# A change to a kernel

A Trainium2 kernel in Tile for eight cores. Each change is traced through the code before it is run; then its result is given, and at the end why.

## The inputs

From the reference program:

~~~python
kernel_name = 'mk_macaron_d2_jaxref_r8_b801ec'
~~~

The reference program's inputs, by name, type and shape, before any split over the cores:

~~~text
L0_attn_x: bfloat16 [1, 1024, 256]
L0_attn_Wq: bfloat16 [256, 256]
L0_attn_Wk: bfloat16 [64, 256]
L0_attn_Wv: bfloat16 [64, 256]
L0_attn_Wo: bfloat16 [256, 256]
L0_ffn_w_gate: bfloat16 [256, 8]
L0_ffn_w1: bfloat16 [8, 256, 512]
L0_ffn_w3: bfloat16 [8, 256, 512]
L0_ffn_w2: bfloat16 [8, 512, 256]
L1_attn_in_proj_w: bfloat16 [10272, 256]
L1_attn_conv_w: bfloat16 [6144, 1, 4]
L1_attn_conv_b: bfloat16 [6144]
L1_attn_dt_bias: bfloat16 [32]
L1_attn_A_log: bfloat16 [32]
L1_attn_D: bfloat16 [32]
L1_attn_norm_w: bfloat16 [4096]
L1_attn_out_proj_w: bfloat16 [256, 4096]
L1_ffn_w_gate: bfloat16 [256, 1024]
L1_ffn_w_up: bfloat16 [256, 1024]
L1_ffn_w_down: bfloat16 [1024, 256]
~~~

## The kernel

This version passes the check below.

~~~python
import numpy as np
import ml_dtypes
import concourse.bass as bass
from concourse import mybir
F32 = mybir.dt.float32
BF = mybir.dt.bfloat16
I32 = mybir.dt.int32
AF = mybir.ActivationFunctionType
OP = mybir.AluOpType
AX = mybir.AxisListType
ET = mybir.EngineType
GROUPS = [list(range(8))]
def input_shard_spec():
    return {}
def _tables():
    half = 4
    inv = 1.0 / (10000.0 ** (np.arange(half, dtype=np.float32) / np.float32(half)))
    ang = np.arange(1024, dtype=np.float32)[:, None] * inv[None, :].astype(np.float32)
    c, s = np.cos(ang), np.sin(ang)
    cs = np.concatenate([c, c, -s, s], axis=1).astype(np.float32)
    cs = cs.reshape(2, 8, 64, 16).transpose(1, 0, 2, 3).reshape(8, 128, 16)
    return np.ascontiguousarray(cs)
def kernel(tc, ins, outs):
    nc = tc.nc
    V, S, PE, GP, SY = nc.vector, nc.scalar, nc.tensor, nc.gpsimd, nc.sync
    out = outs[0]
    pid = nc.sync.partition_id()
    cs_d = nc.inline_tensor(_tables(), name="rope_tab")
    tri_np = np.triu(np.ones((128, 128), np.float32))
    id_d = nc.inline_tensor(np.eye(128, dtype=np.float32), name="ident_tab")
    tri_d = nc.inline_tensor(tri_np, name="tri_tab")
    low8 = np.broadcast_to(np.tril(np.ones((8, 8), np.float32), -1).reshape(1, 64), (128, 64))
    low8_d = nc.inline_tensor(np.ascontiguousarray(low8), name="low8_tab")
    hm = np.zeros((8, 128, 8), np.float32)
    for r in range(8):
        hm[r, :, (r // 4) * 4:(r // 4) * 4 + 4] = 1.0 / 512.0
    hm_d = nc.inline_tensor(hm, name="half_tab")
    from contextlib import ExitStack
    es = ExitStack()
    cp = es.enter_context(tc.tile_pool(name="const", bufs=1))
    wp = es.enter_context(tc.tile_pool(name="work", bufs=2))
    def T(shape, dt, name):
        return cp.tile(list(shape), dt, name=name)
    xs = T([128, 256], F32, "xs")
    xb = T([128, 256], BF, "xb")
    for hf in range(2):
        SY.dma_start(out=xb[hf * 64:hf * 64 + 64, :],
                     in_=ins["L0_attn_x"][0, bass.ds(pid * 64 + hf * 512, 64), :])
    identf = T([128, 128], F32, "identf")
    SY.dma_start(out=identf[:], in_=id_d[:, :])
    wgn = T([128, 2, 8], BF, "wgn")
    SY.dma_start(out=wgn[:], in_=ins["L0_ffn_w_gate"].rearrange("(k p) e -> p k e", p=128))
    low8t = T([128, 64], F32, "low8t")
    SY.dma_start(out=low8t[:], in_=low8_d[:, :])
    ms = ExitStack()
    mop = ms.enter_context(tc.tile_pool(name="moew", bufs=1))
    w1 = [mop.tile([128, 2, 512], BF, name=f"w1_{e}") for e in range(8)]
    w3 = [mop.tile([128, 2, 512], BF, name=f"w3_{e}") for e in range(8)]
    w2 = [mop.tile([128, 4, 256], BF, name=f"w2_{e}") for e in range(8)]
    def load_expert(e):
        SY.dma_start(out=w1[e][:], in_=ins["L0_ffn_w1"][e].rearrange("(k p) i -> p k i", p=128))
        SY.dma_start(out=w3[e][:], in_=ins["L0_ffn_w3"][e].rearrange("(k p) i -> p k i", p=128))
        SY.dma_start(out=w2[e][:], in_=ins["L0_ffn_w2"][e].rearrange("(m p) h -> p m h", p=128))
    for e in range(3):
        load_expert(e)
    wq_n = mop.tile([128, 2, 256], BF, name="wq_n")
    SY.dma_start(out=wq_n[:], in_=ins["L0_attn_Wq"].rearrange("(o p) e -> p o e", p=128))
    wkv_n = mop.tile([128, 256], BF, name="wkv_n")
    SY.dma_start(out=wkv_n[0:64, :], in_=ins["L0_attn_Wk"][:, :])
    SY.dma_start(out=wkv_n[64:128, :], in_=ins["L0_attn_Wv"][:, :])
    wo_n = mop.tile([128, 2, 256], BF, name="wo_n")
    SY.dma_start(out=wo_n[:], in_=ins["L0_attn_Wo"].rearrange("(o p) e -> p o e", p=128))
    cst = T([128, 16], F32, "cst")
    SY.dma_start(out=cst[:], in_=cs_d[bass.ds(pid, 1), :, :].rearrange("a p f -> (a p) f"))
    for e in range(3, 8):
        load_expert(e)
    fwg = T([128, 2, 1024], BF, "fwg")
    fwu = T([128, 2, 1024], BF, "fwu")
    fwd = T([128, 2, 4, 256], BF, "fwd")
    SY.dma_start(out=fwg[:], in_=ins["L1_ffn_w_gate"].rearrange("(k p) i -> p k i", p=128))
    SY.dma_start(out=fwu[:], in_=ins["L1_ffn_w_up"].rearrange("(k p) i -> p k i", p=128))
    SY.dma_start(out=fwd[:], in_=ins["L1_ffn_w_down"].rearrange("(b p j) h -> p b j h", b=2, j=4))
    tri = T([128, 128], F32, "tri")
    SY.dma_start(out=tri[:], in_=tri_d[:, :])
    ipw = ins["L1_attn_in_proj_w"]
    win_n = T([128, 10, 256], BF, "win_n")
    ipb = ipw[0:10240, :].rearrange("(m r p) e -> r p m e", r=8, p=128)
    SY.dma_start(out=win_n[:], in_=ipb[bass.ds(pid, 1)].rearrange("a p m e -> (a p) m e"))
    wdt_n = T([4, 256], BF, "wdt_n")
    dtb = ipw[10240:10272, :].rearrange("(i r) e -> r i e", r=8)
    SY.dma_start(out=wdt_n[:], in_=dtb[bass.ds(pid, 1)].rearrange("a i e -> (a i) e"))
    cw_n = T([128, 6, 4], BF, "cw_n")
    SY.dma_start(out=cw_n[:], in_=ins["L1_attn_conv_w"].rearrange("(m r p) o k -> r p m (o k)", r=8, p=128)
                 [bass.ds(pid, 1)].rearrange("a p m k -> (a p) m k"))
    cb_n = T([128, 6], BF, "cb_n")
    with nc.allow_non_contiguous_dma(reason="small"):
        SY.dma_start(out=cb_n[:], in_=ins["L1_attn_conv_b"].rearrange("(m r p) -> r p m", r=8, p=128)
                     [bass.ds(pid, 1)].rearrange("a p m -> (a p) m"))
        nw_n = T([128, 4], BF, "nw_n")
        SY.dma_start(out=nw_n[:], in_=ins["L1_attn_norm_w"].rearrange("(m r p) -> r p m", r=8, p=128)
                     [bass.ds(pid, 1)].rearrange("a p m -> (a p) m"))
        hv_n = T([128, 3, 4], BF, "hv_n")
        for n, key in enumerate(["L1_attn_dt_bias", "L1_attn_A_log", "L1_attn_D"]):
            SY.dma_start(out=hv_n[:, n, :], in_=ins[key].rearrange("(i r) -> r i", r=8)
                         [bass.ds(pid, 1)].to_broadcast([128, 4]))
    wou_n = T([128, 2, 4, 128], BF, "wou_n")
    opb = ins["L1_attn_out_proj_w"].rearrange("(o q) (i r p) -> r q o i p", q=128, r=8, p=128)
    for o in range(2):
        SY.dma_start(out=wou_n[:, o, :, :], in_=opb[bass.ds(pid, 1), :, o].rearrange("a q i p -> (a q) i p"))
    hmt = T([128, 8], F32, "hmt")
    SY.dma_start(out=hmt[:], in_=hm_d[bass.ds(pid, 1), :, :].rearrange("a p f -> (a p) f"))
    V.tensor_copy(out=xs[:], in_=xb[:])
    identb = T([128, 128], BF, "identb")
    V.tensor_copy(out=identb[:], in_=identf[:])
    wgf = T([128, 2, 8], F32, "wgf")
    V.tensor_copy(out=wgf[:], in_=wgn[:])
    nhalf = T([128, 1], F32, "nhalf")
    GP.memset(nhalf[:], -0.5)
    def rsqrt(v, n, tag):
        y = wp.tile([128, n], F32, name=f"rs_y_{tag}", tag=f"rs_y{n}")
        t = wp.tile([128, n], F32, name=f"rs_t_{tag}", tag=f"rs_t{n}")
        V.tensor_scalar(out=y[:].bitcast(I32), in0=v.bitcast(I32), scalar1=1, scalar2=None,
                        op0=OP.arith_shift_right)
        V.tensor_scalar(out=y[:].bitcast(I32), in0=y[:].bitcast(I32), scalar1=-1.0,
                        scalar2=float(0x5F3759DF), op0=OP.mult, op1=OP.add)
        for _ in range(2):
            V.tensor_tensor(out=t[:], in0=y[:], in1=y[:], op=OP.mult)
            V.scalar_tensor_tensor(out=t[:], in0=t[:], scalar=-0.5, in1=v, op0=OP.mult, op1=OP.mult)
            V.scalar_tensor_tensor(out=y[:], in0=t[:], scalar=1.5, in1=y[:], op0=OP.add, op1=OP.mult)
        return y
    def layernorm(x, tag):
        st = wp.tile([128, 6], F32, name=f"st_{tag}", tag="st")
        mv = wp.tile([128, 2], F32, name=f"mv_{tag}", tag="mv")
        ve = wp.tile([128, 1], F32, name=f"ve_{tag}", tag="ve")
        r = wp.tile([128, 1], F32, name=f"rs_{tag}", tag="rstd")
        V.bn_stats(out=st[:], in_=x)
        V.bn_aggr(out=mv[:], in_=st[:])
        V.tensor_scalar(out=ve[:], in0=mv[:, 1:2], scalar1=1e-5, scalar2=None, op0=OP.add)
        GP.tensor_tensor(out=r[:], in0=ve[:], in1=nhalf[:], op=OP.pow)
        xn = wp.tile([128, 256], F32, name=f"xn_{tag}", tag="xn")
        V.tensor_scalar(out=xn[:], in0=x, scalar1=mv[:, 0:1], scalar2=r[:], op0=OP.subtract, op1=OP.mult)
        return xn
    def ln_T(x, psp, tag, want_f32=False, want_lo=False):
        xn = layernorm(x, tag)
        tp = psp.tile([128, 2, 128], F32, name=f"lnT_{tag}", tag="misc")
        for k in range(2):
            PE.transpose(tp[:, k, :], xn[:, k * 128:(k + 1) * 128], identf[:])
        xT = wp.tile([128, 2, 128], BF, name=f"xT_{tag}", tag="xT")
        V.tensor_copy(out=xT[:], in_=tp[:])
        if want_lo:
            xTl = wp.tile([128, 2, 128], BF, name=f"xTl_{tag}", tag="xTl")
            V.tensor_tensor(out=xTl[:], in0=tp[:], in1=xT[:], op=OP.subtract)
            return xT, xTl
        if not want_f32:
            return xT, None
        xTf = wp.tile([128, 2, 128], F32, name=f"xTf_{tag}", tag="xTf")
        S.copy(out=xTf[:], in_=tp[:])
        return xT, xTf
    wqkvT = mop.tile([128, 2, 384], BF, name="wqkvT")
    woT = mop.tile([128, 2, 256], BF, name="woT")
    def prep_att(psw):
        for k in range(2):
            t = psw.tile([128, 3, 128], BF, name=f"wqk{k}", tag="misc")
            for o in range(2):
                PE.transpose(t[:, o, :], wq_n[:, o, k * 128:(k + 1) * 128], identb[:])
            PE.transpose(t[:, 2, :], wkv_n[:, k * 128:(k + 1) * 128], identb[:])
            V.tensor_copy(out=wqkvT[:, k, :], in_=t[:].rearrange("p a b -> p (a b)"))
        t = psw.tile([128, 2, 2, 128], BF, name="wot", tag="misc")
        for k in range(2):
            for o in range(2):
                PE.transpose(t[:, k, o, :], wo_n[:, o, k * 128:(k + 1) * 128], identb[:])
        V.tensor_copy(out=woT[:], in_=t[:].rearrange("p k a b -> p k (a b)"))
    def moe(x_in, tag, extra=None):
        x_out = T([128, 256], F32, f"xmoe_{tag}")
        with tc.psum_pool(name=f"ps_moe{tag}", bufs=2, reuse_waits="tile") as psp:
            xT, xTf = ln_T(x_in, psp, f"moe{tag}", True)
            lg = psp.tile([128, 8], F32, name=f"lg{tag}", tag="misc")
            for k in range(2):
                PE.matmul(lg[:], lhsT=xTf[:, k, :], rhs=wgf[:, k, :], start=k == 0, stop=k == 1)
            th = wp.tile([128, 8], F32, name=f"th{tag}", tag="r8a")
            S.activation(out=th[:], in_=lg[:], func=AF.Tanh, scale=1.0 / 30.0)
            nm = wp.tile([128, 1], F32, name=f"nm{tag}", tag="r1a")
            V.tensor_reduce(out=nm[:], in_=th[:], axis=AX.X, op=OP.max)
            V.tensor_scalar(out=nm[:], in0=nm[:], scalar1=-30.0, scalar2=None, op0=OP.mult)
            ex = wp.tile([128, 8], F32, name=f"ex{tag}", tag="r8b")
            sm = wp.tile([128, 1], F32, name=f"sm{tag}", tag="r1b")
            S.activation(out=ex[:], in_=th[:], func=AF.Exp, scale=30.0, bias=nm[:], accum_out=sm[:])
            gt = wp.tile([128, 8, 8], F32, name=f"gt{tag}", tag="r64a")
            eq = wp.tile([128, 8, 8], F32, name=f"eq{tag}", tag="r64b")
            ej = ex[:].unsqueeze(1).to_broadcast([128, 8, 8])
            ei = ex[:].unsqueeze(2).to_broadcast([128, 8, 8])
            V.tensor_tensor(out=gt[:], in0=ej, in1=ei, op=OP.is_gt)
            V.tensor_tensor(out=eq[:], in0=ej, in1=ei, op=OP.is_equal)
            V.tensor_tensor(out=eq[:], in0=eq[:], in1=low8t[:].rearrange("p (a b) -> p a b", a=8), op=OP.mult)
            V.tensor_tensor(out=gt[:], in0=gt[:], in1=eq[:], op=OP.add)
            rk = wp.tile([128, 8], F32, name=f"rk{tag}", tag="r8c")
            V.tensor_reduce(out=rk[:], in_=gt[:], axis=AX.X, op=OP.add)
            ri = wp.tile([128, 1], F32, name=f"ri{tag}", tag="r1c")
            V.reciprocal(out=ri[:], in_=sm[:])
            V.tensor_scalar(out=rk[:], in0=rk[:], scalar1=1.5, scalar2=0.5, op0=OP.is_lt, op1=OP.mult)
            wt = wp.tile([128, 8], F32, name=f"wt{tag}", tag="r8d")
            V.scalar_tensor_tensor(out=wt[:], in0=ex[:], scalar=ri[:], in1=rk[:], op0=OP.mult, op1=OP.mult)
            for e in range(8):
                h1 = psp.tile([128, 4, 128], F32, name=f"h1_{tag}{e}", tag="h1")
                h3 = psp.tile([128, 4, 128], F32, name=f"h3_{tag}{e}", tag="h3")
                for (h, w) in ((h1, w1[e]), (h3, w3[e])):
                    for m in range(4):
                        for k in range(2):
                            PE.matmul(h[:, m, :], lhsT=w[:, k, m * 128:(m + 1) * 128], rhs=xT[:, k, :],
                                      start=k == 0, stop=k == 1)
                sg = wp.tile([128, 4, 128], F32, name=f"sg{tag}{e}", tag="sg")
                S.activation(out=sg[:], in_=h1[:], func=AF.Silu)
                hT = wp.tile([128, 4, 128], BF, name=f"hT{tag}{e}", tag="hT")
                V.tensor_tensor(out=hT[:], in0=sg[:], in1=h3[:], op=OP.mult)
                if extra is not None and e == 5:
                    extra(psp)
                o = psp.tile([128, 256], F32, name=f"o{tag}{e}", tag="o")
                for m in range(4):
                    PE.matmul(o[:], lhsT=hT[:, m, :], rhs=w2[e][:, m, :], start=m == 0, stop=m == 3)
                V.scalar_tensor_tensor(out=x_out[:], in0=o[:], scalar=wt[:, e:e + 1],
                                       in1=x_in if e == 0 else x_out[:], op0=OP.mult, op1=OP.add)
        return x_out
    winT = T([128, 2, 10, 128], BF, "winT")
    wdtT = T([128, 2, 4], BF, "wdtT")
    woutT = T([128, 4, 256], BF, "woutT")
    dg = T([128, 6, 4, 128], BF, "dg")
    dD = T([128, 4, 128], BF, "dD")
    hvf = T([128, 3, 4], F32, "hvf")
    cwf = T([128, 6, 4], F32, "cwf")
    cbf = T([128, 6], F32, "cbf")
    nwf = T([128, 4], F32, "nwf")
    trib = T([128, 128], BF, "trib")
    tris = T([128, 128], BF, "tris")
    nA = T([128, 4], F32, "nA")
    def prep_mamba_pool():
        GP.tensor_copy(out=hvf[:], in_=hv_n[:])
        GP.tensor_copy(out=cwf[:], in_=cw_n[:])
        GP.tensor_copy(out=cbf[:], in_=cb_n[:])
        GP.tensor_copy(out=nwf[:], in_=nw_n[:])
        GP.tensor_copy(out=trib[:], in_=tri[:])
        GP.tensor_tensor(out=tris[:], in0=ones32[:], in1=tri[:], op=OP.subtract)
        for m in range(6):
            for k in range(4):
                GP.tensor_scalar(out=dg[:, m, k, :], in0=identb[:], scalar1=cwf[:, m, k:k + 1], scalar2=1.0,
                                 op0=OP.mult, op1=OP.mult)
        for i in range(4):
            GP.tensor_scalar(out=dD[:, i, :], in0=identb[:], scalar1=hvf[:, 2, i:i + 1], scalar2=1.0,
                             op0=OP.mult, op1=OP.mult)
    def prep_mamba(psw):
        for m0 in range(0, 10, 2):
            t = psw.tile([128, 2, 2, 128], BF, name=f"wint{m0}", tag="misc")
            for k in range(2):
                for m in range(2):
                    PE.transpose(t[:, k, m, :], win_n[:, m0 + m, k * 128:(k + 1) * 128], identb[:])
            S.copy(out=winT[:, :, m0:m0 + 2, :], in_=t[:])
        t = psw.tile([128, 2, 4], BF, name="wdtt", tag="misc")
        for k in range(2):
            PE.transpose(t[:, k, :], wdt_n[:, k * 128:(k + 1) * 128], identb[0:4, 0:4])
        S.copy(out=wdtT[:], in_=t[:])
        for i in range(4):
            t = psw.tile([128, 2, 128], BF, name=f"wout{i}", tag="misc")
            for o in range(2):
                PE.transpose(t[:, o, :], wou_n[:, o, i, :], identb[:])
            S.activation(out=woutT[:, i, :], in_=t[:].rearrange("p a b -> p (a b)"), func=AF.Copy,
                         scale=nwf[:, i:i + 1])
    def ffn(x_in, tag, extra=None):
        x_out = T([128, 256], F32, f"xffn_{tag}")
        with tc.psum_pool(name=f"ps_ffn{tag}", bufs=2, reuse_waits="tile") as psp:
            xT, _ = ln_T(x_in, psp, f"ffn{tag}")
            o = psp.tile([128, 256], F32, name=f"fo{tag}", tag="o")
            hs_l = []
            for b in range(2):
                g = psp.tile([128, 4, 128], F32, name=f"fg{tag}{b}", tag="h1")
                u = psp.tile([128, 4, 128], F32, name=f"fu{tag}{b}", tag="h3")
                for (h, w) in ((g, fwg), (u, fwu)):
                    for j in range(4):
                        for k in range(2):
                            PE.matmul(h[:, j, :], lhsT=w[:, k, bass.DynSlice(b * 512 + j, 128, 4)],
                                      rhs=xT[:, k, :], start=k == 0, stop=k == 1)
                sg = wp.tile([128, 4, 128], F32, name=f"fsg{tag}{b}", tag="sg")
                S.activation(out=sg[:], in_=g[:], func=AF.Silu)
                h = wp.tile([128, 4, 128], F32, name=f"fh{tag}{b}", tag="fh")
                V.tensor_tensor(out=h[:], in0=sg[:], in1=u[:], op=OP.mult)
                a = wp.tile([128, 4, 128], F32, name=f"fa{tag}{b}", tag="fa")
                S.activation(out=a[:], in_=h[:], func=AF.Abs)
                av = a[:].rearrange("p (q t) f -> p q t f", t=2)
                mx = wp.tile([128, 2, 128], F32, name=f"fmx{tag}{b}", tag="fmx")
                mn = wp.tile([128, 2, 128], F32, name=f"fmn{tag}{b}", tag="fmn")
                G = wp.tile([128, 2, 2, 128], BF, name=f"fG{tag}{b}", tag="fG")
                V.tensor_tensor(out=mx[:], in0=av[:, :, 0, :], in1=av[:, :, 1, :], op=OP.max)
                V.tensor_tensor(out=mn[:], in0=av[:, :, 0, :], in1=av[:, :, 1, :], op=OP.min)
                V.tensor_tensor(out=G[:, :, 0, :], in0=av[:, :, 0, :], in1=av[:, :, 1, :], op=OP.is_ge)
                V.tensor_scalar(out=G[:, :, 1, :], in0=G[:, :, 0, :], scalar1=-1.0, scalar2=1.0, op0=OP.mult, op1=OP.add)
                CD = wp.tile([128, 3, 128], BF, name=f"fCD{tag}{b}", tag="fCD")
                V.tensor_tensor(out=CD[:, 0, :], in0=mn[:, 0, :], in1=mx[:, 1, :], op=OP.is_ge)
                V.tensor_tensor(out=CD[:, 1, :], in0=mn[:, 1, :], in1=mx[:, 0, :], op=OP.is_gt)
                V.tensor_copy(out=CD[:, 2, :], in_=CD[:, 0, :])
                for q in range(2):
                    V.tensor_tensor(out=G[:, q], in0=G[:, q],
                                    in1=CD[:, q + 1, :].unsqueeze(1).to_broadcast([128, 2, 128]), op=OP.subtract)
                    V.tensor_tensor(out=G[:, q], in0=G[:, q],
                                    in1=CD[:, q, :].unsqueeze(1).to_broadcast([128, 2, 128]), op=OP.max)
                hs = wp.tile([128, 4, 128], BF, name=f"fhs{tag}{b}", tag="fhs")
                V.tensor_tensor(out=hs[:], in0=h[:], in1=G[:].rearrange("p q t f -> p (q t) f"), op=OP.mult)
                hs_l.append(hs)
            if extra is not None:
                extra(psp)
            for b in range(2):
                for j in range(4):
                    PE.matmul(o[:], lhsT=hs_l[b][:, j, :], rhs=fwd[:, b, j, :], start=b == 0 and j == 0,
                              stop=b == 1 and j == 3)
            V.scalar_tensor_tensor(out=x_out[:], in0=o[:], scalar=0.5, in1=x_in, op0=OP.mult, op1=OP.add)
        return x_out
    x1 = moe(xs[:], "a", prep_att)
    x2 = T([128, 256], F32, "x2")
    kvm = mop.tile([128, 384], BF, name="kvm")
    kva = mop.tile([128, 8, 384], BF, name="kva")
    kp = mop.tile([128, 8, 32], BF, name="kp")
    qp = mop.tile([128, 2, 4, 4, 32], BF, name="qp")
    GP.memset(kp[:], 0.0)
    GP.memset(kp[:, :, 24:25], 1.0)
    GP.memset(qp[:], 0.0)
    GP.memset(kvm[:, 256:384], 1.0)
    onesb = T([128, 128], BF, "onesb")
    GP.memset(onesb[:], 1.0)
    zerob = T([128, 128], BF, "zerob")
    GP.memset(zerob[:], 0.0)
    ones32 = T([128, 128], F32, "ones32")
    GP.memset(ones32[:], 1.0)
    qT = mop.tile([128, 2, 4, 128], BF, name="qT")
    SC = 8.0 ** -0.5
    with tc.psum_pool(name="ps_qkv", bufs=1, reuse_waits="tile") as psp:
        xT, xTl = ln_T(x1[:], psp, "att", want_lo=True)
        qkv = psp.tile([128, 384], F32, name="qkv")
        for i, xx in enumerate((xT, xTl)):
            for k in range(2):
                PE.matmul(qkv[:], lhsT=xx[:, k, :], rhs=wqkvT[:, k, :], start=i + k == 0, stop=i + k == 2)
        rr = mop.tile([128, 40, 8], F32, name="rr")
        r2 = mop.tile([128, 40, 8], F32, name="r2")
        qk3 = qkv[:, 0:320].rearrange("p (h d) -> p h d", d=8)
        def rope(lo, hi):
            n = hi - lo
            V.tensor_tensor(out=rr[:, lo:hi, :], in0=qk3[:, lo:hi, :],
                            in1=cst[:, 0:8].unsqueeze(1).to_broadcast([128, n, 8]), op=OP.mult)
            V.tensor_tensor(out=r2[:, lo:hi, 0:4], in0=qk3[:, lo:hi, 4:8],
                            in1=cst[:, 8:12].unsqueeze(1).to_broadcast([128, n, 4]), op=OP.mult)
            V.tensor_tensor(out=r2[:, lo:hi, 4:8], in0=qk3[:, lo:hi, 0:4],
                            in1=cst[:, 12:16].unsqueeze(1).to_broadcast([128, n, 4]), op=OP.mult)
            V.tensor_tensor(out=rr[:, lo:hi, :], in0=rr[:, lo:hi, :], in1=r2[:, lo:hi, :], op=OP.add)
        rope(32, 40)
        kr = rr[:, 32:40, :]
        V.tensor_copy(out=kp[:, :, 0:8], in_=kr)
        V.tensor_copy(out=kp[:, :, 8:16], in_=kr)
        V.tensor_tensor(out=kp[:, :, 16:24], in0=kr, in1=kp[:, :, 0:8], op=OP.subtract)
        ktp = psp.tile([128, 2, 128], BF, name="ktp")
        for s in range(2):
            PE.transpose(ktp[:, s, :], kp[:, s * 4:(s + 1) * 4, :].rearrange("p j d -> p (j d)"), identb[:])
        S.copy(out=kvm[:, 256:384].rearrange("p (h d) -> p h d", d=16)[:, :, 0:8],
               in_=qkv[:, 320:384].rearrange("p (h d) -> p h d", d=8))
        V.tensor_copy(out=kvm[:, 0:256], in_=ktp[:].rearrange("p a b -> p (a b)"))
        with tc.collective(replica_groups=GROUPS, shared_outs=[kva[:]], sems=1, stream="kv") as cc:
            (recv,) = cc.sems
            inc = cc.remote_dma_broadcast_einops(kva[:], kvm[:], remote_sem=recv, repeat="R p f -> S p R f")
            cc.wait_inc(recv, inc, acquire=[kva[:]])
        rope(0, 32)
        sq = mop.tile([128, 40, 8], F32, name="sq")
        V.tensor_tensor(out=sq[:], in0=rr[:], in1=rr[:], op=OP.mult)
        nrm = T([128, 40], F32, "nrm")
        V.tensor_reduce(out=nrm[:], in_=sq[:], axis=AX.X, op=OP.add)
        kms = psp.tile([128, 8], F32, name="kms")
        PE.matmul(kms[:], lhsT=ones32[:], rhs=nrm[:, 32:40], start=True, stop=True)
        b2 = T([128, 8, 4], F32, "b2")
        V.tensor_tensor(out=b2[:], in0=nrm[:, 0:32].rearrange("p (h g) -> p h g", g=4),
                        in1=kms[:].unsqueeze(2).to_broadcast([128, 8, 4]), op=OP.mult)
        b2f = b2[:].rearrange("p h g -> p (h g)")
        V.tensor_scalar(out=b2f, in0=b2f, scalar1=2.56 / 128.0 / 8.0, scalar2=1e-12, op0=OP.mult, op1=OP.add)
        rb = rsqrt(b2f, 32, "qb")
        cq = T([128, 32], F32, "cq")
        V.tensor_tensor(out=cq[:], in0=rb[:], in1=b2f, op=OP.mult)
        V.tensor_scalar(out=cq[:], in0=cq[:], scalar1=-1.0, scalar2=40.0, op0=OP.mult, op1=OP.add)
        for s in range(2):
            qr = rr[:, s * 16:(s + 1) * 16, :].rearrange("p (j g) d -> p g j d", g=4)
            V.tensor_scalar(out=qp[:, s, :, :, 0:8], in0=qr, scalar1=SC, scalar2=None, op0=OP.mult)
            V.tensor_scalar(out=qp[:, s, :, :, 16:24], in0=qr, scalar1=SC, scalar2=None, op0=OP.mult)
            V.tensor_scalar(out=rr[:, s * 16:(s + 1) * 16, :], in0=rr[:, s * 16:(s + 1) * 16, :], scalar1=SC,
                            scalar2=None, op0=OP.mult)
            V.tensor_tensor(out=qp[:, s, :, :, 8:16], in0=qr, in1=qp[:, s, :, :, 0:8], op=OP.subtract)
            V.tensor_scalar(out=qp[:, s, :, :, 24],
                            in0=cq[:, s * 16:(s + 1) * 16].rearrange("p (j g) -> p g j", g=4),
                            scalar1=0.0, scalar2=None, op0=OP.min)
            qtp = psp.tile([128, 4, 128], BF, name=f"qtp{s}")
            for g in range(4):
                PE.transpose(qtp[:, g, :], qp[:, s, g].rearrange("p j d -> p (j d)"), identb[:])
            V.tensor_copy(out=qT[:, s], in_=qtp[:])
    prep_mamba_pool()
    S.activation(out=nA[:], in_=hvf[:, 1, :], func=AF.Exp)
    V.tensor_scalar(out=nA[:], in0=nA[:], scalar1=-1.0, scalar2=None, op0=OP.mult)
    ctok = mop.tile([128, 256], BF, name="ctok")
    cT = mop.tile([128, 2, 128], BF, name="cT")
    with tc.psum_pool(name="ps_att", bufs=1, reuse_waits="tile") as psp, \
            tc.tile_pool(name="pexp", bufs=6) as pp, \
            tc.manual_schedule(engines={ET.PE, ET.Activation}):
        pairs = [(s, R, jj) for s in range(2) for R in range(8) for jj in range(2)]
        oc, exs = {}, {}
        def emit_sc(n):
            s, R, jj = pairs[n]
            sc = psp.tile([128, 2, 512], F32, name=f"sc{n}", tag="sc", bufs=3)
            for j2 in range(2):
                j = jj * 2 + j2
                PE.matmul(sc[:, j2, :], lhsT=kva[32 * j:32 * j + 32, R, s * 128:(s + 1) * 128],
                          rhs=qT[32 * j:32 * j + 32, s].rearrange("p g q -> p (g q)"), start=True, stop=True)
            exs[n] = pp.tile([128, 2, 512], BF, name=f"ex{n}", tag="ex")
            S.activation(out=exs[n][:], in_=sc[:], func=AF.Exp)
        def emit_pv(n):
            s, R, jj = pairs[n]
            if R == 0 and jj == 0:
                oc[s] = psp.tile([128, 512], F32, name=f"oc{s}", tag="oc", bufs=2)
                PE.matmul(oc[s][:], lhsT=zerob[:], rhs=qT[:, s].rearrange("p g q -> p (g q)"), start=True,
                          stop=False, skip_group_check=True)
            for j2 in range(2):
                j = jj * 2 + j2
                kv = s * 4 + j
                PE.matmul(oc[s][32 * j:32 * j + 16, :], lhsT=kva[:, R, 256 + kv * 16:256 + kv * 16 + 16],
                          rhs=exs[n][:, j2, :], start=False, stop=R == 7, tile_position=(0, 32 * j),
                          skip_group_check=True)
        tz = {}
        def norm_a(s):
            ocs = wp.tile([128, 4, 128], F32, name=f"ocs{s}", tag="ocs")
            ov = oc[s][:].rearrange("p (g q) -> p g q", g=4)
            if s == 0:
                V.tensor_copy(out=ocs[:], in_=ov)
            else:
                V.tensor_copy(out=ocs[:, 0:2], in_=ov[:, 0:2])
                S.copy(out=ocs[:, 2:4], in_=ov[:, 2:4])
            tz[s] = psp.tile([128, 4, 4, 32], F32, name=f"tz{s}", tag="oc", bufs=2)
            return ocs
        def norm_b(s, ocs):
            for g in range(4):
                PE.transpose(tz[s][:, g].rearrange("p j d -> p (j d)"), ocs[:, g, :], identf[:])
            rz = wp.tile([128, 4, 4], F32, name=f"rz{s}", tag="rz")
            V.reciprocal(out=rz[:], in_=tz[s][:, :, :, 8])
            V.tensor_tensor(out=ctok[:, s * 128:(s + 1) * 128].rearrange("p (j g d) -> p g j d", j=4, g=4),
                            in0=tz[s][:, :, :, 0:8], in1=rz[:].unsqueeze(3).to_broadcast([128, 4, 4, 8]), op=OP.mult)
        emit_sc(0)
        emit_sc(1)
        for u in range(1, 16):
            emit_sc(2 * u)
            emit_sc(2 * u + 1)
            emit_pv(2 * u - 2)
            emit_pv(2 * u - 1)
            if u == 8:
                ocs0 = norm_a(0)
            if u == 11:
                norm_b(0, ocs0)
        emit_pv(30)
        emit_pv(31)
        ocs1 = norm_a(1)
        norm_b(1, ocs1)
        ct = psp.tile([128, 2, 128], BF, name="ct", tag="sc", bufs=3)
        ao = psp.tile([128, 256], F32, name="ao", tag="sc", bufs=3)
        for s in range(2):
            PE.transpose(ct[:, s, :], ctok[:, s * 128:(s + 1) * 128], identb[:])
        V.tensor_copy(out=cT[:], in_=ct[:])
        for s in range(2):
            PE.matmul(ao[:], lhsT=cT[:, s, :], rhs=woT[:, s, :], start=s == 0, stop=s == 1)
        V.tensor_tensor(out=x2[:], in0=ao[:], in1=x1[:], op=OP.add)
    x3 = moe(x2[:], "b")
    ms.close()
    mam = es.enter_context(tc.tile_pool(name="mam", bufs=1, reuse_waits="tile"))
    x4 = ffn(x3[:], "a", prep_mamba)
    x5 = T([128, 256], F32, "x5")
    xTa = mam.tile([128, 8, 2, 2, 64], BF, name="xTa")
    pre = mam.tile([128, 6, 1027], BF, name="pre")
    xc = mam.tile([128, 6, 1024], BF, name="xc")
    gt = mam.tile([128, 4, 1024], BF, name="gt")
    GP.memset(pre[:, :, 0:3], 0.0)
    with tc.psum_pool(name="ps_ln5", bufs=1, reuse_waits="tile") as psp:
        xT, _ = ln_T(x4[:], psp, "mam")
        with tc.collective(replica_groups=GROUPS, shared_outs=[xTa[:]], sems=1, stream="xt") as cc:
            (recv,) = cc.sems
            inc = cc.remote_dma_broadcast_einops(
                xTa[:].rearrange("p R k h j -> p R (k h j)"), xT[:].rearrange("p k f -> p (k f)"),
                remote_sem=recv, repeat="R p f -> S p R f")
            cc.wait_inc(recv, inc, acquire=[xTa[:]])
    dtf = T([128, 8, 4], F32, "dtf")
    af = T([128, 8, 4], F32, "af")
    ab = T([128, 8, 4], BF, "ab")
    dec = T([128, 8, 4], F32, "dec")
    etot = T([128, 8, 4], F32, "etot")
    epst = T([128, 1], F32, "epst")
    GP.memset(epst[:], 1e-6)
    state = [T([128, 4, 128], BF, f"state{i}") for i in range(2)]
    ta = mam.tile([128, 8, 4, 128], BF, name="ta")
    yb = ta
    Eall = mam.tile([128, 8, 2, 4, 128], BF, name="Eall")
    etI = mam.tile([128, 7, 4, 128], BF, name="etI")
    with tc.psum_pool(name="ps_mam", bufs=1, reuse_waits="tile") as psp, \
            tc.tile_pool(name="m2", bufs=3) as mp:
        def bank(name, tag, shape=(128, 4, 128), dt=F32, bufs=2):
            return psp.tile(list(shape), dt, name=name, tag=tag, bufs=bufs)
        def fill(n):
            warm = bank(f"warm{n}", "D", (128, 512))
            for _ in range(n):
                tc.keep_in_program_order(PE.matmul(warm[:], lhsT=identb[:], start=True, stop=True,
                                                   rhs=dg[:, 0].rearrange("p k f -> p (k f)")))
        fill(5)
        order = tc.manual_schedule(engines={ET.Activation})
        order.__enter__()
        tc.keep_in_program_order(S.preload_act_table_set("natural_log_exp_and_others"))
        dps = bank("dps", "X", (128, 8, 4), bufs=1)
        for c in range(8):
            hf, c4 = divmod(c, 4)
            for b in range(2):
                for k in range(2):
                    PE.matmul(dps[64 * b:64 * b + 64, c, :], lhsT=xTa[:, 2 * c4 + b, k, hf, :], rhs=wdtT[:, k, :],
                              start=k == 0, stop=k == 1, tile_position=(0, 64 * b))
        V.tensor_tensor(out=dtf[:], in0=dps[:], in1=hvf[:, 0, :].unsqueeze(1).to_broadcast([128, 8, 4]), op=OP.add)
        tx = T([128, 8, 4], F32, "tx")
        dtr = dtf[:].rearrange("p c h -> p (c h)")
        V.scalar_tensor_tensor(out=tx[:].rearrange("p c h -> p (c h)"), in0=dtr,
                               scalar=-1.0, in1=dtr, op0=OP.mult, op1=OP.min)
        S.activation(out=tx[:], in_=tx[:], func=AF.Exp)
        S.activation(out=tx[:], in_=tx[:], func=AF.Ln, bias=1.0)
        V.scalar_tensor_tensor(out=dtr, in0=dtr, scalar=0.0, in1=tx[:].rearrange("p c h -> p (c h)"),
                               op0=OP.max, op1=OP.add)
        V.tensor_tensor(out=af[:], in0=dtf[:], in1=nA[:].unsqueeze(1).to_broadcast([128, 8, 4]), op=OP.mult)
        V.tensor_copy(out=ab[:], in_=af[:])
        cum = bank("cum", "B", (128, 2, 32), bufs=1)
        PE.matmul(cum[:, 0, :], lhsT=tri[:], rhs=af[:].rearrange("p c h -> p (c h)"), start=True, stop=True)
        PE.matmul(cum[:, 1, :], lhsT=ones32[:], rhs=af[:].rearrange("p c h -> p (c h)"), start=True, stop=True)
        cums = T([128, 2, 32], F32, "cums")
        V.tensor_copy(out=cums[:], in_=cum[:])
        V.tensor_tensor(out=cums[:, 0, :], in0=cums[:, 1, :], in1=cums[:, 0, :], op=OP.subtract)
        for c in range(8):
            for h in range(4):
                eng = V if c in (0, 1, 4) else GP
                eng.tensor_scalar(out=ta[:, c, h, :], in0=tris[:], scalar1=af[:, c, h:h + 1], scalar2=1.0,
                                  op0=OP.mult, op1=OP.mult)
        def decay_vectors():
            S.activation(out=dec[:].rearrange("p c h -> p (c h)"), in_=cums[:, 0, :], func=AF.Exp)
            S.activation(out=etot[:].rearrange("p c h -> p (c h)"), in_=cums[:, 1, :], func=AF.Exp)
            V.tensor_tensor(out=dec[:], in0=dec[:], in1=dtf[:], op=OP.mult)
        def decays(c):
            for n in range(2):
                dd = bank(f"dd{c}_{n}", "D")
                for h in range(4):
                    PE.matmul(dd[:, h, :], lhsT=ta[:, c, h, :] if n == 0 else
                              ab[:, c, h:h + 1].to_broadcast([128, 128]), rhs=trib[:], start=True, stop=True)
                S.activation(out=Eall[:, c, n], in_=dd[:], func=AF.Exp)
        def proj(hf, m):
            pj = bank(f"pj{hf}{m}", "P", (128, 512))
            for k in range(2):
                PE.matmul(pj[:], lhsT=winT[:, k, m, :], rhs=xTa[:, :, k, hf, :], start=k == 0, stop=k == 1)
            if m < 4:
                S.activation(out=gt[:, m, hf * 512:(hf + 1) * 512], in_=pj[:], func=AF.Silu)
            else:
                V.tensor_copy(out=pre[:, m - 4, 3 + hf * 512:3 + (hf + 1) * 512], in_=pj[:])
        def conv(hf, m):
            mm = m - 4
            if m == 7 or (hf, m) == (0, 6):
                cs = mp.tile([128, 512], F32, name=f"cs{hf}{m}", tag="cs", bufs=2)
                V.tensor_scalar(out=cs[:], in0=pre[:, mm, hf * 512:hf * 512 + 512], scalar1=cwf[:, mm, 0:1],
                                scalar2=cbf[:, mm:mm + 1], op0=OP.mult, op1=OP.add)
                for k in range(1, 4):
                    V.scalar_tensor_tensor(out=cs[:], in0=pre[:, mm, hf * 512 + k:hf * 512 + k + 512],
                                           scalar=cwf[:, mm, k:k + 1], in1=cs[:], op0=OP.mult, op1=OP.add)
                S.activation(out=xc[:, mm, hf * 512:(hf + 1) * 512], in_=cs[:], func=AF.Silu)
                return
            spare = {(0, 4): "X", (0, 5): "B"}.get((hf, m))
            cv = bank(f"cv{hf}{m}", spare or "C", (128, 512), bufs=1 if spare else 2)
            for k in range(4):
                PE.matmul(cv[:], lhsT=dg[:, mm, k, :], rhs=pre[:, mm, hf * 512 + k:hf * 512 + k + 512],
                          start=k == 0, stop=k == 3)
            S.activation(out=xc[:, mm, hf * 512:(hf + 1) * 512], in_=cv[:], func=AF.Silu, bias=cbf[:, mm:mm + 1])
        ss = [T([128, 16], F32, f"ss{hf}") for hf in range(2)]
        Ms, xdts, cprs, xtoks, xsts, Ys = {}, {}, {}, {}, {}, {}
        def state_rows(c):
            ts = slice(c * 128, (c + 1) * 128)
            cpr = cprs[c] = mp.tile([128, 4, 128], BF, name=f"cpr{c}", tag="cpr", bufs=7)
            GP.tensor_tensor(out=cpr[:], in0=Eall[:, c, 1],
                             in1=xc[:, 5, ts].unsqueeze(1).to_broadcast([128, 4, 128]), op=OP.mult)
        def chunk_a(c):
            ts = slice(c * 128, (c + 1) * 128)
            xtp = bank(f"xtp{c}", "X", (128, 5, 128), BF, 1)
            for h in range(5):
                PE.transpose(xtp[:, h, :], xc[:, h, ts], identb[:])
            cbp = bank(f"cbp{c}", "B", (128, 128), bufs=1)
            PE.matmul(cbp[:], lhsT=xc[:, 4, ts], rhs=xc[:, 5, ts], start=True, stop=True)
            xtok = xtoks[c] = mp.tile([128, 5, 128], BF, name=f"xtok{c}", tag="xtok")
            (V.tensor_copy if c < 4 else S.copy)(out=xtok[:], in_=xtp[:])
            cbm = mp.tile([128, 128], BF, name=f"cbm{c}", tag="cbm")
            V.tensor_tensor(out=cbm[:], in0=cbp[:], in1=tri[:], op=OP.mult)
            if 0 < c < 4:
                state_rows(c)
            M = Ms[c] = mp.tile([128, 4, 128], BF, name=f"M{c}", tag="M")
            V.tensor_tensor(out=M[:], in0=Eall[:, c, 0], in1=cbm[:].unsqueeze(1).to_broadcast([128, 4, 128]),
                            op=OP.mult)
            if c < 7:
                xst = xsts[c] = mp.tile([128, 4, 128], BF, name=f"xst{c}", tag="xst")
                GP.tensor_tensor(out=xst[:], in0=xtok[:, 0:4, :],
                                 in1=dec[:, c, :].unsqueeze(2).to_broadcast([128, 4, 128]), op=OP.mult)
            xdt = xdts[c] = mp.tile([128, 4, 128], BF, name=f"xdt{c}", tag="xdt")
            for h in range(4):
                V.tensor_scalar(out=xdt[:, h, :], in0=xtok[:, h, :], scalar1=dtf[:, c, h:h + 1], scalar2=None,
                                op0=OP.mult)
        def chunk_b(c):
            chunk_r(c)
            chunk_y(c)
            chunk_g(c)
            chunk_s(c)
        def chunk_r(c):
            if c < 7:
                stp = bank(f"stp{c}", "D")
                PE.matmul(stp[:].rearrange("p h d -> p (h d)"), lhsT=xtoks[c][:, 4, :],
                          rhs=xsts[c][:].rearrange("p h d -> p (h d)"), start=True, stop=c == 0,
                          skip_group_check=True)
                if c > 0:
                    for h in range(4):
                        PE.matmul(stp[:, h, :], lhsT=etI[:, c, h, :], rhs=state[c % 2][:, h, :], start=False,
                                  stop=True, skip_group_check=True)
                S.copy(out=state[(c + 1) % 2][:], in_=stp[:])
        def chunk_y(c):
            ts = slice(c * 128, (c + 1) * 128)
            Y = bank(f"Y{c}", "D")
            for h in range(4):
                PE.matmul(Y[:, h, :], lhsT=xdts[c][:, h, :], rhs=Ms[c][:, h, :], start=True, stop=False)
                PE.matmul(Y[:, h, :], lhsT=dD[:, h, :], rhs=xc[:, h, ts], start=False, stop=c == 0)
                if c > 0:
                    PE.matmul(Y[:, h, :], lhsT=state[c % 2][:, h, :], rhs=cprs[c][:, h, :], start=False, stop=True)
            Ys[c] = Y
        def chunk_g(c):
            ts = slice(c * 128, (c + 1) * 128)
            V.tensor_tensor(out=yb[:, c], in0=Ys[c][:], in1=gt[:, :, ts], op=OP.mult)
        def chunk_s(c):
            hf, c4 = divmod(c, 4)
            ysq = mp.tile([128, 4, 128], BF, name=f"ysq{c}", tag="ysq")
            if c < 4:
                V.tensor_tensor(out=ysq[:], in0=yb[:, c], in1=yb[:, c], op=OP.mult)
            else:
                S.activation(out=ysq[:], in_=yb[:, c], func=AF.Square)
            ssp = bank(f"ssp{c}", "B", (128, 4), bufs=1)
            for h in range(4):
                PE.matmul(ssp[:, h:h + 1], lhsT=ysq[:, h, :], rhs=onesb[:, 0:1], start=True, stop=True)
            V.tensor_copy(out=ss[hf][:, c4 * 4:c4 * 4 + 4], in_=ssp[:])
        ssa = [T([128, 8, 16], F32, f"ssa{hf}") for hf in range(2)]
        def sums(hf):
            with tc.collective(replica_groups=GROUPS, shared_outs=[ssa[hf][:]], sems=1, stream=f"ss{hf}") as cc:
                (recv,) = cc.sems
                inc = cc.remote_dma_broadcast_einops(ssa[hf][:], ss[hf][:], remote_sem=recv, repeat="R p f -> S p R f")
                cc.wait_inc(recv, inc, acquire=[ssa[hf][:]])
        rsb = {}
        def rstd(hf):
            sm = T([128, 16, 8], F32, f"ssm{hf}")
            V.tensor_tensor(out=sm[:], in0=ssa[hf][:].rearrange("p r f -> p f r"),
                            in1=hmt[:].unsqueeze(1).to_broadcast([128, 16, 8]), op=OP.mult)
            vr = T([128, 16], F32, f"vr{hf}")
            V.tensor_reduce(out=vr[:], in_=sm[:], axis=AX.X, op=OP.add)
            S.activation(out=vr[:], in_=vr[:], func=AF.Sqrt, bias=epst[:])
            rsf = T([128, 16], F32, f"rsf{hf}")
            V.reciprocal(out=rsf[:], in_=vr[:])
            rsb[hf] = T([128, 16], BF, f"rsb{hf}")
            V.tensor_copy(out=rsb[hf][:], in_=rsf[:])
        ops, pos = {}, {}
        def outp(hf, c4):
            c = hf * 4 + c4
            ys = yb[:, c]
            rp = bank(f"rp{c}", "P")
            for h in range(4):
                PE.matmul(rp[:, h, :], lhsT=rsb[hf][:, c4 * 4 + h:c4 * 4 + h + 1].to_broadcast([128, 128]),
                          rhs=identb[:], start=True, stop=True)
            if hf == 0 or c4 % 2:
                rps = mp.tile([128, 4, 128], BF, name=f"rps{c}", tag="rps")
                S.copy(out=rps[:], in_=rp[:])
                (GP if hf == 0 else V).tensor_tensor(out=ys, in0=ys, in1=rps[:], op=OP.mult)
            else:
                V.tensor_tensor(out=ys, in0=ys, in1=rp[:], op=OP.mult)
        def outm(hf, c4):
            c = hf * 4 + c4
            if c4 == 0:
                ops[hf] = [bank(f"op{hf}{eh}", "C", (128, 512)) for eh in range(2)]
            for eh in range(2):
                for h in range(4):
                    PE.matmul(ops[hf][eh][:, c4 * 128:(c4 + 1) * 128], lhsT=woutT[:, h, eh * 128:(eh + 1) * 128],
                              rhs=yb[:, c, h, :], start=h == 0, stop=h == 3)
        def exchange(hf):
            po = mp.tile([128, 8, 2, 64], BF, name=f"po{hf}", tag="po")
            pr = mp.tile([128, 8, 2, 64], BF, name=f"pr{hf}", tag="pr")
            for eh in range(2):
                (S.copy if eh == 0 or hf == 0 else V.tensor_copy)(
                    out=po[:, :, eh, :], in_=ops[hf][eh][:].rearrange("p (s j) -> p s j", s=8))
            with tc.collective(replica_groups=GROUPS, shared_outs=[pr[:]], sems=1, stream=f"a2a{hf}") as cc:
                (recv,) = cc.sems
                inc = cc.remote_dma_broadcast_einops(
                    pr[:].rearrange("p r k j -> p r (k j)"), po[:].rearrange("p s k j -> p s (k j)"),
                    remote_sem=recv, rearrange="R p S f -> S p R f")
                cc.wait_inc(recv, inc, acquire=[pr[:]])
            pos[hf] = pr
        def resid(hf):
            pr = pos[hf]
            xo = bank(f"xo{hf}", "P", (128, 256))
            ps = slice(hf * 64, hf * 64 + 64)
            for k in range(2):
                for R in range(8):
                    PE.matmul(xo[ps, k * 128:(k + 1) * 128], lhsT=pr[:, R, k, :], rhs=identb[:],
                              start=R == 0, stop=R == 7, tile_position=(0, hf * 64))
            V.tensor_tensor(out=x5[ps, :], in0=xo[ps, :], in1=x4[ps, :], op=OP.add)
        def carry(c, eng):
            for h in range(4):
                eng.tensor_scalar(out=etI[:, c, h, :], in0=identb[:], scalar1=etot[:, c, h:h + 1], scalar2=1.0,
                                  op0=OP.mult, op1=OP.mult)
        proj(0, 8)
        proj(0, 9)
        todo = [(0, 6), (0, 4), (0, 7), (0, 5), (1, 8), (1, 9), (1, 6), (1, 7)]
        for c in range(8):
            decays(c)
            proj(*todo[c])
            if c == 1:
                decay_vectors()
        for m in (8, 9, 4, 5, 6, 7):
            conv(0, m)
        proj(1, 4)
        proj(1, 5)
        for c in range(1, 7):
            carry(c, V if c < 4 else GP)
        chunk_a(0)
        for m in range(4):
            proj(0, m)
        order.__exit__(None, None, None)
        chunk_a(1)
        chunk_b(0)
        conv(1, 6)
        conv(1, 8)
        conv(1, 9)
        chunk_a(2)
        chunk_b(1)
        conv(1, 7)
        conv(1, 4)
        conv(1, 5)
        chunk_a(3)
        chunk_b(2)
        for m in range(4):
            proj(1, m)
        for c in range(4, 8):
            state_rows(c)
        chunk_a(4)
        order = tc.manual_schedule(engines={ET.PE, ET.Activation, ET.DVE, ET.Pool})
        order.__enter__()
        for c in range(3, 8):
            if c < 6:
                chunk_a(c + 2)
            chunk_r(c)
            chunk_y(c)
            if c > 3:
                chunk_s(c - 1)
            if c == 4:
                sums(0)
            chunk_g(c)
            if c == 5:
                rstd(0)
            if c == 6:
                outp(0, 0)
                outp(0, 1)
        chunk_s(7)
        sums(1)
        outp(0, 2)
        outm(0, 0)
        outp(0, 3)
        outm(0, 1)
        outm(0, 2)
        rstd(1)
        outm(0, 3)
        exchange(0)
        fill(3)
        outp(1, 0)
        outp(1, 1)
        outm(1, 0)
        outp(1, 2)
        outm(1, 1)
        outp(1, 3)
        outm(1, 2)
        outm(1, 3)
        exchange(1)
        S.preload_act_table_set("silu_and_others")
        resid(0)
        resid(1)
        order.__exit__(None, None, None)
    x6 = ffn(x5[:], "b")
    xob = T([128, 256], BF, "xob")
    V.tensor_copy(out=xob[:], in_=x6[:])
    fin = T([128, 8, 256], BF, "fin")
    with tc.collective(replica_groups=GROUPS, shared_outs=[fin[:]], sems=1, stream="fin") as cc:
        (recv,) = cc.sems
        inc = cc.remote_dma_broadcast_einops(fin[:], xob[:], remote_sem=recv, repeat="R p f -> S p R f")
        cc.wait_inc(recv, inc, acquire=[fin[:]])
    ov = out[0].rearrange("(hf r j) e -> hf j r e", hf=2, r=8)
    for hf in range(2):
        SY.dma_start(out=ov[hf], in_=fin[hf * 64:hf * 64 + 64, :, :])
    es.close()
~~~

## The check

Each version is built for the chip and then run in the instruction-level simulator with its race detector on. The run must end, and the outputs must be finite and agree with the reference within bounds. A version can fail by a data race, a semaphore race, a deadlock, NaN or inf, wrong values, a read of memory that it has not written, or a refusal by the build. The simulator fills memory that was never written with NaN and refuses most reads of bytes that still belong to an earlier tile. Tile gives a tile its slot at its first write; tiles of one tag take their slots in the order in which the code first writes them, while other ready work may be reordered; a deadlock over slots is found when the kernel is built.

## Change 1, to the kernel above

~~~diff
--- before.py
+++ after.py
@@ -740,14 +740,14 @@
         chunk_b(2)
         for m in range(4):
             proj(1, m)
-        for c in range(4, 8):
-            state_rows(c)
         chunk_a(4)
         order = tc.manual_schedule(engines={ET.PE, ET.Activation, ET.DVE, ET.Pool})
         order.__enter__()
+        state_rows(4)
         for c in range(3, 8):
             if c < 6:
                 chunk_a(c + 2)
+                state_rows(c + 2)
             chunk_r(c)
             chunk_y(c)
             if c > 3:
@@ -763,16 +763,16 @@
         chunk_s(7)
         sums(1)
         outp(0, 2)
+        outp(0, 3)
         outm(0, 0)
-        outp(0, 3)
+        fill(2)
+        rstd(1)
         outm(0, 1)
+        outp(1, 0)
+        outp(1, 1)
         outm(0, 2)
-        rstd(1)
         outm(0, 3)
         exchange(0)
-        fill(3)
-        outp(1, 0)
-        outp(1, 1)
         outm(1, 0)
         outp(1, 2)
         outm(1, 1)
~~~

### Trace

1. The diff, in order.
 - Hunk 1a removes the loop `for c in range(4, 8): state_rows(c)` that stood before `chunk_a(4)`. It touches tag `cpr`, `Eall`, `xc[:, 5]` and Pool.
 - Hunk 1b adds `state_rows(4)` right after `order.__enter__()`, and `state_rows(c + 2)` after `chunk_a(c + 2)` under `if c < 6`.
 - Hunk 2 moves `outp(0, 3)` before `outm(0, 0)`, replaces `fill(3)` by an earlier `fill(2)`, moves `rstd(1)` before `outm(0, 1)`, and moves `outp(1, 0)` and `outp(1, 1)` before `outm(0, 2)`. It touches tags `P`, `C`, `D`, `rps`, and `rsb[1]`, `yb`.

2. Does every `cprs[c]` exist before its reader? `chunk_a` itself calls `state_rows` for c = 1, 2, 3. The new calls give 4 before the loop, then 5, 6, 7 at trips c = 3, 4, 5. `chunk_y(3)` reads `cprs[3]`; `chunk_y(4)` at trip 4 reads the one made before the loop; `chunk_y(5)` reads the one from trip 3; `chunk_y(7)` reads the one from trip 5. Each of 1 to 7 is made once, always ahead of its matmul.

3. Can Pool stall in its now fixed order? Tag `cpr` has `bufs=7` and exactly seven tiles, so no `cpr` write waits for a slot. Their inputs are `Eall[:, c, 1]`, filled by `decays`, and `xc[:, 5, ts]`; for c from 4 up that is the output of `conv(1, 9)`, written earlier. Pool runs cpr4 before the loop, then xst5 and cpr5 at trip 3. xst5 takes the slot of xst2, whose reader is `chunk_r(2)`, inside `chunk_b(2)`, before the region. At trip 4, xst6 needs `chunk_r(3)`, placed in trip 3. At trip 5, `chunk_a(7)` makes no xst, and cpr7 follows. No cycle appears.

4. Does the `P` tag (two banks) still rotate? The writes go rp0, rp1 (trip 6), rp2, rp3, rp4, rp5, rp6, rp7, xo0, xo1. rp2 needs the `S.copy` of rp0, and rp3 that of rp1, both earlier on ScalarE. rp4 needs the copy into rps2 and rp5 the one into rps3, both now placed before `rstd(1)`. rp6 needs the VectorE multiply inside `outp(1, 0)`, and rp7 the copy in `outp(1, 1)`. Every release is issued ahead of its claimant.

5. Tag `rps` has three slots: rps0, rps1, rps2, then rps3 on slot 0, rps5 on slot 1, rps7 on slot 2. Each release is a Pool multiply of `outp(0, 0)`, `outp(0, 1)` or `outp(0, 2)`. They depend on ScalarE copies earlier than the new claim, and not on anything after it.

6. Is `rsb[1]` ready for the earlier `outp(1, 0)`? `rstd(1)` assigns and writes it just before `outm(0, 1)`, and `outp(1, 0)` comes after. `ssa[1]` comes from `sums(1)`, still ahead, with `cc.wait_inc(recv, inc, acquire=[ssa[hf][:]])`. Every core sends `ss[1]` before reaching the dependent work, and the data of that send needs only `chunk_s(7)` and older results. No core waits for a later act of a peer here. The collective order stays ss1, a2a0, a2a1.

7. Do the `C` banks clash? `ops[0]` takes both slots at `outm(0, 0)`; `ops[1]` is first written at `outm(1, 0)`, which still follows `exchange(0)` and its two reads. Between the `ops[0]` parts stand matmuls to tags `D` and `P` only, other banks. The Trainium skill's PSUM page says a starting matmul clears accumulation bits, not data, over its bank. Each `h` group of four is complete before the next column block starts, so finished sums survive.

8. `fill(2)` creates `warm2`, distinct from `warm5`. In tag `D` the sequence ends stp6, Y6, Y7, warm2, so warm2 takes Y6's bank, whose read `chunk_g(6)` is earlier on VectorE. Its two matmuls each start and stop, reading `identb` and `dg`, long written. Nobody reads the result.

9. In-place `yb`: could `outm` see unscaled rows? `outm(0, 1)`, `outm(0, 2)` and `outm(0, 3)` follow their `outp`. `outm(1, 0)` follows `outp(1, 0)` on chunk 4. `outp(1, 0)` scales `yb[:, 4]` after `chunk_s(4)` squared it at trip 5. `outp(1, 1)` likewise follows `chunk_s(5)` at trip 6. The automatic dependencies on these tiles add the waits.

10. Operands are the same instructions on the same engines: Pool still touches only SBUF in `state_rows` and in the half-0 multiply. No space is added; one bank shape is renamed.

11. The riskiest new access is the early use of `rsb[1]` and bank `P` by `outp(1, 0)`. It is closed by `rstd(1)` standing earlier and by the copy to rps2. Nothing found breaks ordering, values or slots, so a pass is forecast.

Verdict before the run: it passes the check (chance of passing: 93 in 100).

### Result

The version passed the check.

## Why change 1 passed

A near version deadlocked:

~~~text
concourse.bass_interp.DeadlockException: Deadlock detected!
Tile op10_2275 (needed by I-2277, InstMatmult from kernel.py::683) is waiting for a slot of tag 'C' of pool 'ps_mam' (bufs=2); all of that tag's slots are held by op00_2223, op01_2224.
If the tiles on a line above must be live at the same time, raise bufs= for their tag or give some of them another tag.
Core 0, ins I-2278, InstMatmult from kernel.py::683 deadlocked waiting for instruction I-2277, InstMatmult from kernel.py::683 to start in instruction I-2278
Core 0, ins I-2279, InstMatmult from kernel.py::683 deadlocked waiting for instruction I-2278, InstMatmult from kernel.py::683 to start in instruction I-2279
[cut]
~~~

From that version to this one:

~~~diff
--- before.py
+++ after.py
@@ -772,8 +772,8 @@
         outp(1, 1)
         outm(0, 2)
+        outm(0, 3)
+        exchange(0)
         outm(1, 0)
         outp(1, 2)
-        outm(0, 3)
-        exchange(0)
         outm(1, 1)
         outp(1, 3)
~~~

The easiest place to break is tag `C`, which `bank` gives `bufs=2`. `ops[0]` takes both slots at `outm(0, 0)`. `outm(1, 0)` asks for two more, and a slot frees only after every access to its old tile: the matmuls up to `outm(0, 3)` and the two copies in `exchange(0)`.

The region runs under `tc.manual_schedule` with PE, Activation, DVE and Pool, so PE keeps the written order. In this version `outm(0, 3)` and `exchange(0)` stand before `outm(1, 0)`. The claim therefore waits only for work that is already ahead of it.

The near version put `outm(1, 0)` and `outp(1, 2)` before them. Its message says that op10_2275 waits for a slot of tag 'C' while op00_2223 and op01_2224 hold both. The matmuls of `outm(0, 3)` that would finish those tiles stood behind the blocked matmul on PE, and the copies need their results. The slot count and the holders come from the message, the order from the code.

The other moves keep the same property. `cpr` has seven tiles for `bufs=7`. `rp4` reuses the bank of `rp2`, whose copy is issued earlier. `rstd(1)` precedes `outp(1, 0)`.

The trace in hindsight. Step 7 decided it: `ops[0]` takes both `C` slots, and `ops[1]` "is first written at `outm(1, 0)`, which still follows `exchange(0)` and its two reads". The near version's deadlock shows that this order is needed. Step 11 named `rsb[1]` and bank `P` as the riskiest access, and its closing lines hold, but the margin shown by a run lies in tag `C`. The recounts agree: `cpr` 1 to 7 in seven slots, `xst5` on the slot of `xst2`, `rp4` on that of `rp2`, `rps` tiles 0, 1, 2, 3, 5, 7 in three slots, and `warm2` on the slot of `Y6`. The pass settles the Pool and `P` order for the build and simulator. Behaviour on a chip: not run.

To carry over. When calls are interleaved inside a manually scheduled region, check for each tag whose slots are all held that the last matmul and the last read of the old tiles are written before the first write of the next ones.
